# A change to a kernel

A Trainium2 kernel in raw Bass. Each change is traced through the code before it is run; then its result is given, and at the end why.

## The inputs

From the reference program:

~~~python
kernel_name = 'mk_sandwich_d1_jaxref_r8_cc53a6'
~~~

The reference program's inputs, by name, type and shape:

~~~text
L0_attn_x: float32 [1, 1024, 256]
L0_attn_w_norm: float32 [256]
L0_attn_W_in: float32 [1552, 256]
L0_attn_w_conv: float32 [512, 1, 4]
L0_attn_dt_bias: float32 [16]
L0_attn_A_log: float32 [16]
L0_attn_W_h2i: float32 [512, 16]
L0_attn_W_out: float32 [256, 512]
L0_ffn_gate_w: float32 [64, 256]
L0_ffn_e_bias: float32 [64]
L0_ffn_w1: float32 [64, 128, 256]
L0_ffn_w2: float32 [64, 256, 128]
L0_ffn_shared_up_w: float32 [512, 256]
L0_ffn_shared_down_w: float32 [256, 512]
~~~

## The kernel

This version passes the check below. Parts that the changes do not touch are left out, as marked.

~~~python
from contextlib import ExitStack
import numpy as np
import concourse.bass as bass
from concourse import mybir
P = 128
T, D = 1024, 256
NT = T // P
KD = D // P
DI, H, N, TAPS = 512, 16, 16, 4
CI = DI // P
HN = H * N
# ... lines 12 to 17 stand in the diff
SHW = 512
SC = SHW // P
PAIRS = E // 2
RING = 8
LN_EPS, RMS_EPS, SCALE = 1e-5, 1.1920929e-07, 2.5
BIG = 1e30
NSLOT = E * CAP
YB = 4
YG = 2 * TOPK
# ... lines 27 to 31 left out
AX_X = mybir.AxisListType.X
XI0, DT0, B0, C0, Z0 = 0, CI, CI + R, CI + 2 * R, CI + 3 * R
NPROJ = Z0 + CI
# ... lines 35 to 37 left out
C_KEY = C_TRI + P
C_LOW = C_KEY + NT
# ... lines 40 to 47 stand in the diff
    c[:, C_ID:C_ID + P] = np.eye(P)
    for q in range(2):
# ... lines 50 to 54 left out
    g = np.arange(NG)
    c[:, C_LOW:C_LOW + NG * NG] = (g[None, :] < g[:, None]).reshape(-1)
    c[:, C_EB:C_EB + E] = 64 * np.arange(E) + 1
# ... lines 58 to 64 stand in the diff
    y_dram = nc.dram_tensor("slot_rows", [NSLOT + P, D], F32, kind="Internal").ap()
    x_v = x.rearrange("b (i p) d -> p (b i) d", p=P)
# ... lines 67 to 69 left out
    with ExitStack() as ctx:
        def sb(name, shape, dt=F32):
            return ctx.enter_context(nc.sbuf_tensor(name, shape, dt))
        def sem(name):
# ... lines 74 to 80 stand in the diff
        xl_sb = sb("xl_sb", [P, NT, D])
        xn_sb = sb("xn_sb", [P, NT, D])
        xT_sb = sb("xT_sb", [P, KD, T])
# ... lines 84 to 94 left out
        gw_sb = sb("gw_sb", [P, KD, E])
        eb_sb = sb("eb_sb", [P, E])
        su_sb = sb("su_sb", [P, KD, SHW])
        sd_sb = sb("sd_sb", [P, SC, D])
        ch_sb = sb("ch_sb", [P, CI * TAPS + KD + 2 * R])
# ... lines 100 to 102 left out
        a_log = ch_sb[:, CI * TAPS + KD + R:CI * TAPS + KD + 2 * R]
        neg_a = sb("neg_a", [P, R])
        ring = sb("ring", [P, RING, 2, 2 * D])
        st = sb("st", [P, NT, 6])
        mv = sb("mv", [P, NT, 2])
        var = sb("var", [P, NT])
        rstd = sb("rstd", [P, NT])
# ... lines 110 to 115 stand in the diff
        y_sb = sz_flat[:, 2048:2048 + YB * D].rearrange("p (s d) -> p s d", s=YB)
        xgT = sz_flat[:, 3072:3584].rearrange("p (s n) -> p s n", s=2)
        hr = sz_flat[:, 3584:3840].rearrange("p (s c) -> p s c", s=2)
        hx = sz_flat[:, 3840:4096].rearrange("p (s c) -> p s c", s=2)
        sp_flat = sp_sb[:, :, :].rearrange("p r t -> p (r t)")
        dt_flat = dt_sb[:, :, :].rearrange("p r t -> p (r t)")
        da_flat = da_sb[:, :, :].rearrange("p r t -> p (r t)")
        b_flat = b_sb[:, :, :].rearrange("p r t -> p (r t)")
        yg = cv_sb[:, :, :].rearrange("p c t -> p (c t)")[:, 0:YG * D].rearrange("p (s d) -> p s d", s=YG)
        score = sp_flat[:, 0:512].rearrange("p (i e) -> p i e", e=E)
# ... lines 126 to 137 stand in the diff
        masked2 = b_flat[:, 544:544 + NT * (E + 2)].rearrange("p (i e) -> p i e", e=E + 2)
        top8 = b_flat[:, 1100:1100 + 8 * NT].rearrange("p (i k) -> p i k", k=8)
# ... lines 140 to 147 left out
        sel_b = sb("sel_b", [P, NT, E], BF16)
        wk = sb("wk", [P, NT, 8])
        wsum = sb("wsum", [P, NT])
# ... lines 151 to 158 left out
        fnm = sb("fnm", [P, 2])
        acc = sb("acc", [P, 2, D])
# ... lines 161 to 167 stand in the diff
        wh_loaded = sem("wh_loaded")
        wo_loaded = sem("wo_loaded")
        gw_loaded = sem("gw_loaded")
        eb_loaded = sem("eb_loaded")
        su_loaded = sem("su_loaded")
        sd_loaded = sem("sd_loaded")
        ring_loaded = [sem(f"ring_loaded{s}") for s in range(RING)]
        dve_link = sem("dve_link")
# ... lines 176 to 182 stand in the diff
        xT_in_psum = sem("xT_in_psum")
        xT_ready = sem("xT_ready")
# ... lines 185 to 199 left out
        h2i_done = sem("h2i_done")
        gated_ready = sem("gated_ready")
# ... lines 202 to 207 stand in the diff
        logits_done = sem("logits_done")
        score_ready = sem("score_ready")
        consts_b = sem("consts_b")
        sel_ready = sem("sel_ready")
# ... lines 212 to 218 left out
        up_s_done = sem("up_s_done")
        up_s_read = sem("up_s_read")
# ... lines 221 to 226 stand in the diff
        up_done = sem("up_done")
        relu_ready = sem("relu_ready")
        hid_ready = sem("hid_ready")
        down_done = sem("down_done")
        y_ready = sem("y_ready")
# ... lines 232 to 235 left out
        row_added = sem("row_added")
# ... lines 237 to 244 left out
        block = ctx.enter_context(nc.Block())
        def load_slot(sp, s, j):
# ... lines 247 to 255 stand in the diff
            sp.dma_start(wo_sb[:], w_out.rearrange("(c p) n -> p c n", p=P)).then_inc(wo_loaded, 16)
            sp.dma_start(gw_sb[:], gate_w.rearrange("(k p) n -> p k n", p=P)).then_inc(gw_loaded, 16)
            sp.dma_start(eb_sb[:], e_bias).then_inc(eb_loaded, 16)
            sp.dma_start(su_sb[:], w_su.rearrange("(k p) n -> p k n", p=P)).then_inc(su_loaded, 16)
            sp.dma_start(sd_sb[:], w_sd.rearrange("(c p) n -> p c n", p=P)).then_inc(sd_loaded, 16)
            for s in range(RING):
                load_slot(sp, s, s)
            sp.wait_ge(zrow_ready, 1)
            sp.dma_start(y_pairs[NSLOT // P, :, :], zrow[:]).then_inc(zrow_stored, 16)
            for h in range(2):
                sp.wait_ge(xf_ready, HI * (h + 1))
                sp.dma_start(xf_v[:, HI * h:HI * (h + 1), :], xn_sb[:, HI * h:HI * (h + 1), :]).then_inc(xf_stored, 16)
            with sp.Fori(0, PAIRS // RING - 1) as it:
                for q in range(RING):
# ... lines 270 to 272 left out
                    sp.dma_start(ring[:, q, :, :].rearrange("p b n -> p (b n)"),
                                 w_exp[bass.ds(it * RING + (RING + q), 1), :, :].rearrange("a p n -> (a p) n"))\
                        .then_inc(ring_loaded[q], 16)
            for q in range(RING):
                j = PAIRS - RING + q
                sp.wait_ge(y_ready, j + 1)
                sp.dma_start(y_pairs[j, :, :], y_sb[:, q % YB, :]).then_inc(y_stored[q % YB], 16)
            with sp.Fori(0, NT // 2) as it:
                for u in range(2):
                    sp.wait_ge(fin_ready, it * 2 + (u + 1))
                    sp.dma_start(out_v[:, bass.ds(it * 2 + u, 1), :], x_sb[:, bass.ds(it * 2 + u, 1), :])\
                        .then_inc(out_stored, 16)
            sp.wait_ge(out_stored, 16 * NT)
        @block.gpsimd
# ... lines 287 to 303 stand in the diff
                if j >= RING:
                    pool.wait_ge(gT_done, j - RING + 1)
                pool.indirect_dma_start(out=xg[:, j % RING, :], out_offset=None, in_=xf_dram,
                                        in_offset=bass.IndirectOffsetOnAxis(ap=tok_u[:, j:j + 1], axis=0))\
                    .then_inc(gathered[j % RING], 16)
            pool.wait_ge(slot_ready, 1)
            for s in range(YB):
                pool.wait_ge(y_stored[s], 16 * (PAIRS // YB))
            pool.wait_ge(zrow_stored, 16)
            for n in range(NT * TOPK):
                if n >= YG:
                    pool.wait_ge(row_added, n - YG + 1)
# ... lines 316 to 320 left out
        def _(act):
            a = nc.scalar
            links = [0]
            def link(ins):
# ... lines 325 to 341 stand in the diff
                                 scale=w_norm[:, k:k + 1]).then_inc(xT_ready, 1)
            def softplus_and_decay(h):
                s = slice(HT * h, HT * (h + 1))
                for r in range(R):
                    act.wait_ge(dt_read, R * h + r + 1)
                    a.activation(sp_sb[:, r, s], bank[4 + (NPROJ * h + DT0 + r) % 4][:], ACT.Abs,
                                 bias=dt_bias[:, r:r + 1]).then_inc(abs_ready, 1)
# ... lines 349 to 351 left out
                for r in range(R):
                    a.activation(sp_sb[:, r, s], sp_sb[:, r, s], ACT.Ln, bias=1.0).then_inc(sp_ready, 1)
# ... lines 354 to 362 left out
            for h in range(2):
# ... lines 364 to 373 left out
                    act.wait_ge(conv_ready, CI * h + c + 1)
                    a.activation(cv_sb[:, c, s], cv_sb[:, c, s], ACT.Silu).then_inc(xs_ready, 1)
# ... lines 376 to 394 stand in the diff
                dst = hs_sb[:, m, HT * h:HT * (h + 1)]
# ... lines 396 to 404 stand in the diff
                    a.activation(xgT[:, q % 2, :], bank[q % 2][:, 0:D], ACT.Copy)\
# ... lines 406 to 411 stand in the diff
                    a.activation(fsd[:, u:u + 1], fva[:, u:u + 1], ACT.Sqrt)\
                        .then_inc(fsd_ready, 1)
                    act.wait_ge(fnm_ready, it * 2 + (u + 1))
                    a.activation(lnf[:, u, :], acc[:, u, :], ACT.Identity, bias=fnm[:, u:u + 1],
                                 scale=frs[:, u:u + 1]).then_inc(lnf_ready, 1)
        @block.vector
        def _(dve):
            v = nc.vector
            links = [0]
            def link(ins):
# ... lines 422 to 460 stand in the diff
                link(v.tensor_scalar(cv_sb[:, c, s], xi_sb[:, c, HT * h:HT * h + HT], taps[:, c, 0:1], None, ALU.mult))
                for k in range(1, TAPS):
                    ins = v.scalar_tensor_tensor(out=cv_sb[:, c, s], in0=xi_sb[:, c, HT * h + k:HT * h + k + HT],
# ... lines 464 to 476 left out
            def scan(h, r):
                s = slice(HT * h, HT * (h + 1))
                dve.wait_ge(mean_done, R * h + r + 1)
                v.tensor_tensor(dt_sb[:, r, s], bank[R * h + r][:], dt_sb[:, r, s], ALU.mult).then_inc(mean_read, 1)
                dve.wait_ge(mean_read, R * h + r + 1)
                dve.wait_ge(b_ready, R * h + r + 1)
                link(v.tensor_tensor(b_sb[:, r, s], dt_sb[:, r, s], b_sb[:, r, s], ALU.mult))
                first = 0.0 if h == 0 else sp_sb[:, r, HT - 1:HT]
                dve.wait_ge(da_ready, R * h + r + 1)
# ... lines 486 to 494 stand in the diff
                for r in range(R):
                    step_size(h, r)
                convolve(h, CI - 1)
                for r in range(R):
# ... lines 499 to 576 stand in the diff
            pos = bank[1][:].rearrange("p (i e) -> p i e", e=E)
            link(v.scalar_tensor_tensor(out=biased, in0=pos, scalar=float(CAP), in1=sel_b[:], op0=ALU.is_lt, op1=ALU.mult))
            keep_h = biased.rearrange("p (h i) e -> p i h e", h=2)
            key_h = cst[:, C_KEY:C_KEY + NT].rearrange("p (h i) -> p i h", h=2).unsqueeze(3).to_broadcast([P, HI, 2, E])
            v.tensor_tensor(keyt, keep_h, key_h, ALU.mult).then_inc(keyt_ready, 1)
# ... lines 582 to 611 left out
            def expert_steps(it):
                for q in range(RING):
                    dve.wait_ge(relu_ready, it * RING + (q + 1))
                    v.tensor_tensor(hx[:, q % 2, :], hr[:, q % 2, :], bank[2 + q % 2][:, 0:P], ALU.mult)\
                        .then_inc(hid_ready, 1)
                    dve.wait_ge(down_done, it * RING + (q + 1))
                    if not (type(it) is int and q < YB):
                        dve.wait_ge(y_stored[q % YB], 16 * ((RING // YB) * it + q // YB))
                    v.tensor_copy(y_sb[:, q % YB, :], bank[4 + q % 2][:, 0:D]).then_inc(y_ready, 1)
                    if q % 4 == 1:
                        tile = bass.ds(it * 2 + q // 4, 1)
                        for k in range(TOPK):
                            v.scalar_tensor_tensor(
                                out=junk[:, k, :], in0=slotk[:, tile, :].rearrange("p i e -> p (i e)"),
                                scalar=slot8[:, tile, k:k + 1].rearrange("p i e -> p (i e)"),
                                in1=gatek[:, tile, :].rearrange("p i e -> p (i e)"),
                                op0=ALU.is_equal, op1=ALU.mult,
                                accum_out=wk[:, tile, k:k + 1].rearrange("p i e -> p (i e)")).then_inc(wk_done, 1)
            expert_steps(0)
            with dve.Fori(1, PAIRS // RING) as it:
                expert_steps(it)
# ... lines 633 to 642 stand in the diff
                    dve.wait_ge(fin_link, it * OWN + own[0])
                for u in range(2):
                    tile = bass.ds(it * 2 + u, 1)
# ... lines 646 to 656 stand in the diff
                    v.tensor_scalar(fva[:, u:u + 1], fmv[:, u, 1:2], LN_EPS, None, ALU.add).then_inc(fvar_ready, 1)
                    dve.wait_ge(fsd_ready, it * 2 + (u + 1))
                    step(v.reciprocal(frs[:, u:u + 1], fsd[:, u:u + 1]))
                    v.scalar_tensor_tensor(out=fnm[:, u:u + 1], in0=fmv[:, u, 0:1], scalar=-1.0, in1=frs[:, u:u + 1],
                                           op0=ALU.mult, op1=ALU.mult).then_inc(fnm_ready, 1)
                    dve.wait_ge(lnf_ready, it * 2 + (u + 1))
                    x1 = x_sb[:, tile, :].rearrange("p i d -> p (i d)")
                    v.tensor_tensor(x1, x1, lnf[:, u, :], ALU.add).then_inc(fin_ready, 1)
                assert own[0] == OWN
        @block.tensor
        def _(pe):
            t = nc.tensor
            pe.wait_ge(cst_loaded, 16)
# ... lines 670 to 683 left out
            def project(h, first, last):
                for m in range(first, last):
                    n = NPROJ * h + m
                    if n >= 4:
                        wait_left(n - 4)
                    for k in range(KD):
                        ins = t.matmul(bank[4 + n % 4][:], win_sb[:, k, P * m:P * (m + 1)],
                                       xT_sb[:, k, HT * h:HT * (h + 1)], start=(k == 0), stop=(k == KD - 1))
                    ins.then_inc(proj_done, 1)
            def means(h):
                for r in range(R):
                    for q in range(2):
                        c = 2 * r + q
                        pe.wait_ge(xs_ready, CI * h + c + 1)
                        ins = t.matmul(bank[R * h + r][:], cst[:, C_SEL + P * q:C_SEL + P * (q + 1)],
                                       cv_sb[:, c, HT * h:HT * (h + 1)], start=(q == 0), stop=(q == 1))
                    ins.then_inc(mean_done, 1)
# ... lines 701 to 715 stand in the diff
                    if h:
                        pe.wait_ge(gated_ready, c + 1)
                    for r in range(R):
                        ins = t.matmul(bank[4 + c][:], wh_sb[:, r, P * c:P * (c + 1)],
# ... lines 720 to 725 stand in the diff
                    for c in range(CI):
# ... lines 727 to 746 stand in the diff
                if n >= 2:
                    pe.wait_ge(up_s_read, n - 1)
                for k in range(KD):
                    ins = t.matmul(bank[4 + n % 2][:], su_sb[:, k, P * m:P * (m + 1)],
# ... lines 751 to 757 stand in the diff
                t.matmul(bank[1][:, E * (i + 1):E * NT].rearrange("p (i e) -> p i e", e=E), ones_b[:],
                         sel_b[:, i, :].unsqueeze(1).to_broadcast([P, rest, E]), start=False, stop=(rest == 1))
            for i in range(HI):
                ins = t.matmul(bank[2][:, 0:E], ones_b[:], sel_b[:, i, :], start=(i == 0), stop=(i == HI - 1))
            ins.then_inc(pos_done, 1)
            pe.wait_ge(keyt_ready, 1)
# ... lines 764 to 814 stand in the diff
    import concourse.bacc as bacc
# ... lines 816 to 850 left out
~~~

## The check

Each version is built for the chip and then run in the instruction-level simulator with its race detector on. The run must end, and the outputs must be finite and agree with the reference within bounds. A version can fail by a data race, a semaphore race, a deadlock, NaN or inf, wrong values, a read of memory that it has not written, or a refusal by the build. The simulator fills memory that was never written with NaN and refuses most reads of bytes that still belong to an earlier tile. The race detector takes semaphore waits and drains, with what follows from them, as order. Queue order serves between TensorE's matmuls and transposes, except in the row-tile case below; on another engine it does not order a compute instruction's write after an earlier compute instruction's read, whatever the distance. It also counts as data races, when nothing orders them, two engines on one PSUM bank and 32-partition quadrant, reads included; two matmuls from different row tiles of one tiling mode into one bank and quadrant; and two Pool instructions in which different Q7 cores both read or both write the same 16 partitions, the cores being counted from each operand's start partition. A wait on an engine's compute instruction covers its earlier compute instructions. Most reads of SBUF or PSUM bytes last written under another tensor's name are refused, padding included.

## Change 1, to the kernel above

~~~diff
--- before.py
+++ after.py
@@ -12,6 +12,8 @@
 R = HN // P
 HT = T // 2
 HI = NT // 2
+GT = 2
+NGR = NT // GT
 E, CAP, TOPK, NG, TOPG = 64, 64, 6, 8, 4
 GE = E // NG
 EI = 128
@@ -40,8 +42,7 @@
 C_EB = C_LOW + NG * NG
 C_PAIR = C_EB + E
 C_PAR = C_PAIR + PAIRS
-C_MH = C_PAR + 2
-NCONST = C_MH + 4
+NCONST = C_PAR + 2
 def constants():
     c = np.zeros((P, NCONST), np.float32)
     p = np.arange(P)
@@ -58,7 +59,6 @@
     e = p % E
     c[:, C_PAIR:C_PAIR + PAIRS] = (e[:, None] // 2) == np.arange(PAIRS)[None, :]
     c[:, C_PAR:C_PAR + 2] = (e[:, None] % 2) == np.arange(2)[None, :]
-    c[:, C_MH:C_MH + 4] = -0.5
     return c
 def program(nc, x, consts, w_in, chan, w_h2i, w_out, gate_w, e_bias, w_exp, w_su, w_sd, out):
     xf_dram = nc.dram_tensor("xf_rows", [T, D], F32, kind="Internal").ap()
@@ -74,7 +74,6 @@
             return ctx.enter_context(nc.semaphore(name))
         cst = sb("cst", [P, NCONST])
         ident = cst[:, C_ID:C_ID + P]
-        minus_half = cst[:, C_MH:C_MH + 4]
         ones_b = sb("ones_b", [P, P], BF16)
         tri_b = sb("tri_b", [P, P], BF16)
         x_sb = sb("x_sb", [P, NT, D])
@@ -110,6 +109,8 @@
         nmr = sb("nmr", [P, NT])
         msq = sb("msq", [P, NT])
         rms = sb("rms", [P, NT])
+        std = sb("std", [P, NT])
+        warm = sb("warm", [P, 3])
         hs_sb = xi_sb[:, :, 0:T]
         sz_flat = sz_sb[:, :, :].rearrange("p c t -> p (c t)")
         xg = sz_flat[:, 0:2048].rearrange("p (s d) -> p s d", s=RING)
@@ -126,12 +127,12 @@
         biased = sp_flat[:, 512:1024].rearrange("p (i e) -> p i e", e=E)
         slotk = sp_flat[:, 1024:1536].rearrange("p (i e) -> p i e", e=E)
         gatek = sp_flat[:, 1536:2048].rearrange("p (i e) -> p i e", e=E)
-        t4 = [dt_flat[:, 256 * n:256 * n + 256].rearrange("p (g m) -> p g m", m=4) for n in range(2)]
-        t2 = [dt_flat[:, 512 + 128 * n:640 + 128 * n].rearrange("p (g m) -> p g m", m=2) for n in range(4)]
-        g1 = [dt_flat[:, 1024 + 64 * n:1088 + 64 * n] for n in range(5)]
-        gmask = dt_flat[:, 1408:1472]
-        cmp_a = da_flat[:, 0:512]
-        cmp_b = da_flat[:, 512:1024]
+        t4 = [dt_flat[:, 128 * n:128 * n + 128].rearrange("p (g m) -> p g m", m=4) for n in range(2)]
+        t2 = [dt_flat[:, 512 + 64 * n:576 + 64 * n].rearrange("p (g m) -> p g m", m=2) for n in range(4)]
+        g1 = [dt_flat[:, 1024 + 32 * n:1056 + 32 * n] for n in range(5)]
+        gmask = dt_flat[:, 1408:1440]
+        cmp_a = da_flat[:, 0:256]
+        cmp_b = da_flat[:, 512:768]
         picked = da_flat[:, 1024:1536].rearrange("p (i e) -> p i e", e=E)
         keyt = da_flat[:, 1536:2048].rearrange("p (i h e) -> p i h e", i=HI, h=2)
         masked = b_flat[:, 0:NT * (E + 2)].rearrange("p (i e) -> p i e", e=E + 2)
@@ -161,7 +162,7 @@
         lnf = sb("lnf", [P, 2, D])
         zrow = sb("zrow", [P, D])
         bank = [ctx.enter_context(nc.psum_tensor(f"bank{n}", [P, 512], F32)) for n in range(8)]
-        x_loaded = [sem(f"x_loaded{h}") for h in range(2)]
+        x_loaded = [sem(f"x_loaded{g}") for g in range(NGR)]
         cst_loaded = sem("cst_loaded")
         win_loaded = sem("win_loaded")
         ch_loaded = sem("ch_loaded")
@@ -176,7 +177,7 @@
         act_link = sem("act_link")
         pads_zeroed = sem("pads_zeroed")
         var_ready = sem("var_ready")
-        pow_done = sem("pow_done")
+        std_ready = sem("std_ready")
         nmr_ready = sem("nmr_ready")
         ln_ready = sem("ln_ready")
         xn_ready = sem("xn_ready")
@@ -202,6 +203,7 @@
         mix_done = sem("mix_done")
         mix_read = sem("mix_read")
         xf_ready = sem("xf_ready")
+        x1_ready = sem("x1_ready")
         xf_stored = sem("xf_stored")
         xfT_in_psum = sem("xfT_in_psum")
         xfT_ready = sem("xfT_ready")
@@ -221,6 +223,7 @@
         hs_ready = sem("hs_ready")
         down_s_done = sem("down_s_done")
         shared_ready = sem("shared_ready")
+        warm_zeroed = sem("warm_zeroed")
         gathered = [sem(f"gathered{s}") for s in range(RING)]
         gT_done = sem("gT_done")
         gT_ready = sem("gT_ready")
@@ -247,9 +250,10 @@
             sp.dma_start(ring[:, s, :, :].rearrange("p b n -> p (b n)"), w_exp[j, :, :]).then_inc(ring_loaded[s], 16)
         @block.sync
         def _(sp):
-            sp.dma_start(x_sb[:, 0:HI, :], x_v[:, 0:HI, :]).then_inc(x_loaded[0], 16)
-            sp.dma_start(cst[:], consts).then_inc(cst_loaded, 16)
-            sp.dma_start(x_sb[:, HI:NT, :], x_v[:, HI:NT, :]).then_inc(x_loaded[1], 16)
+            for g in range(NGR):
+                sp.dma_start(x_sb[:, GT * g:GT * (g + 1), :], x_v[:, GT * g:GT * (g + 1), :]).then_inc(x_loaded[g], 16)
+                if g == 1:
+                    sp.dma_start(cst[:], consts).then_inc(cst_loaded, 16)
             sp.dma_start(ch_sb[:], chan).then_inc(ch_loaded, 16)
             sp.dma_start(win_sb[:], w_in.rearrange("(k p) n -> p k n", p=P)).then_inc(win_loaded, 16)
             sp.dma_start(wh_sb[:], w_h2i.rearrange("(r p) n -> p r n", p=P)).then_inc(wh_loaded, 16)
@@ -287,17 +291,16 @@
         def _(pool):
             g = nc.gpsimd
             g.memset(xi_sb[:, :, 0:TAPS - 1], 0.0).then_inc(pads_zeroed, 1)
+            g.memset(warm[:, 0:1], 0.0).then_inc(warm_zeroed, 1)
             g.memset(ones_b[:], 1.0).then_inc(consts_b, 1)
             g.memset(zrow[:], 0.0).then_inc(zrow_ready, 1)
             pool.wait_ge(cst_loaded, 16)
             g.tensor_copy(tri_b[:], cst[:, C_TRI:C_TRI + P]).then_inc(consts_b, 1)
-            steps = [(var, rstd, h) for h in range(2)] + [(msq, rms, h) for h in range(2)]
-            for h in range(2):
-                steps += [(var, rstd, h), (var, rstd, h)]
-            for n, (src, dst, h) in enumerate(steps):
-                pool.wait_ge(var_ready, n + 1)
-                g.tensor_tensor(out=dst[:, HI * h:HI * (h + 1)], in0=src[:, HI * h:HI * (h + 1)],
-                                in1=minus_half, op=ALU.pow).then_inc(pow_done, 1)
+            for g in range(NGR):
+                pool.wait_ge(ln_ready, NT + GT * (g + 1))
+                gs = slice(GT * g, GT * (g + 1))
+                nc.gpsimd.tensor_tensor(out=x_sb[:, gs, :], in0=x_sb[:, gs, :], in1=xl_sb[:, gs, :], op=ALU.add)\
+                    .then_inc(x1_ready, 1)
             pool.wait_ge(tok_ready, 1)
             pool.wait_ge(xf_stored, 32)
             for j in range(PAIRS):
@@ -325,17 +328,28 @@
                 links[0] += 1
                 ins.then_inc(act_link, 1)
                 act.wait_ge(act_link, links[0])
-            act.wait_ge(ch_loaded, 16)
-            link(a.activation(neg_a[:], a_log, ACT.Exp))
-            link(a.mul(neg_a[:], neg_a[:], -1.0))
-            def normalise(dst, src, i):
-                a.activation(dst[:, i, :], src[:, i, :], ACT.Identity, bias=nmr[:, i:i + 1],
-                             scale=rstd[:, i:i + 1]).then_inc(ln_ready, 1)
+            roots = [0]
+            act.wait_ge(warm_zeroed, 1)
+            def root(src, g):
+                roots[0] += 1
+                act.wait_ge(var_ready, roots[0])
+                a.activation(std[:, GT * g:GT * (g + 1)], src[:, GT * g:GT * (g + 1)], ACT.Sqrt).then_inc(std_ready, 1)
+            def normalise(dst, src, g, n, ready):
+                act.wait_ge(nmr_ready, n)
+                for i in range(GT * g, GT * (g + 1)):
+                    a.activation(dst[:, i, :], src[:, i, :], ACT.Identity, bias=nmr[:, i:i + 1],
+                                 scale=rstd[:, i:i + 1]).then_inc(ready, 1)
+            root(var, 0)
+            for g in range(NGR):
+                normalise(xl_sb, x_sb, g, g + 1, ln_ready)
+                if g + 1 < NGR:
+                    root(var, g + 1)
+                root(msq, g)
             for h in range(2):
-                act.wait_ge(nmr_ready, h + 1)
-                for i in range(HI * h, HI * (h + 1)):
-                    normalise(xl_sb, x_sb, i)
-            for h in range(2):
+                if h == 1:
+                    act.wait_ge(ch_loaded, 16)
+                    link(a.activation(neg_a[:], a_log, ACT.Exp))
+                    link(a.mul(neg_a[:], neg_a[:], -1.0))
                 for k in range(KD):
                     act.wait_ge(xT_in_psum, KD * h + k + 1)
                     a.activation(xT_sb[:, k, HT * h:HT * (h + 1)], bank[KD * h + k][:], ACT.Copy,
@@ -376,19 +390,23 @@
                 for c in range(CI):
                     leave(h, Z0 + c, sz_sb[:, c, s], z_ready, ACT.Silu)
             for h in range(2):
-                act.wait_ge(nmr_ready, 2 + 2 * h + 1)
-                for i in range(HI * h, HI * (h + 1)):
-                    normalise(xl_sb, xn_sb, i)
-                act.wait_ge(nmr_ready, 2 + 2 * h + 2)
-                for i in range(HI * h, HI * (h + 1)):
-                    a.activation(xn_sb[:, i, :], x_sb[:, i, :], ACT.Identity, bias=nmr[:, i:i + 1],
-                                 scale=rstd[:, i:i + 1]).then_inc(xf_ready, 1)
+                ga, gb = 2 * h, 2 * h + 1
+                n = NGR + 2 * ga
+                root(var, ga)
+                normalise(xl_sb, xn_sb, ga, n + 1, ln_ready)
+                root(var, gb)
+                root(var, ga)
+                normalise(xl_sb, xn_sb, gb, n + 2, ln_ready)
+                normalise(xn_sb, x_sb, ga, n + 3, xf_ready)
+                root(var, gb)
+                normalise(xn_sb, x_sb, gb, n + 4, xf_ready)
+                a.activation(warm[:, 1 + h:2 + h], warm[:, 0:1], ACT.Sigmoid)
                 for k in range(KD):
                     act.wait_ge(xfT_in_psum, KD * h + k + 1)
-                    a.activation(xT_sb[:, k, HT * h:HT * (h + 1)], bank[4 + KD * h + k][:], ACT.Copy)\
-                        .then_inc(xfT_ready, 1)
-            act.wait_ge(logits_done, 1)
-            a.activation(score, bank[0][:].rearrange("p (i e) -> p i e", e=E), ACT.Sigmoid).then_inc(score_ready, 1)
+                    a.activation(xT_sb[:, k, HT * h:HT * (h + 1)], bank[4 + k][:], ACT.Copy).then_inc(xfT_ready, 1)
+                act.wait_ge(logits_done, h + 1)
+                a.activation(score[:, HI * h:HI * (h + 1), :], bank[6][:, 0:HI * E].rearrange("p (i e) -> p i e", e=E),
+                             ACT.Sigmoid).then_inc(score_ready, 1)
             for n in range(2 * SC):
                 m, h = n % SC, n // SC
                 act.wait_ge(up_s_done, n + 1)
@@ -396,9 +414,6 @@
                 a.activation(dst, bank[4 + n % 2][:], ACT.Relu).then_inc(up_s_read, 1)
                 act.wait_ge(up_s_read, n + 1)
                 a.activation(dst, dst, ACT.Square).then_inc(hs_ready, 1)
-            for i in range(NT):
-                act.wait_ge(down_s_done, i + 1)
-                a.activation(xl_sb[:, i, :], bank[6 + i % 2][:, 0:D], ACT.Copy).then_inc(shared_ready, 1)
             with act.Fori(0, PAIRS // RING) as it:
                 for q in range(RING):
                     act.wait_ge(gT_done, it * RING + (q + 1))
@@ -406,6 +421,9 @@
                         .then_inc(gT_ready, 1)
                     act.wait_ge(up_done, it * RING + (q + 1))
                     a.activation(hr[:, q % 2, :], bank[2 + q % 2][:, 0:P], ACT.Relu).then_inc(relu_ready, 1)
+            for i in range(NT):
+                act.wait_ge(down_s_done, i + 1)
+                a.activation(xl_sb[:, i, :], bank[6 + i % 2][:, 0:D], ACT.Copy).then_inc(shared_ready, 1)
             with act.Fori(0, NT // 2) as it:
                 for u in range(2):
                     act.wait_ge(fvar_ready, it * 2 + (u + 1))
@@ -422,39 +440,52 @@
                 links[0] += 1
                 ins.then_inc(dve_link, 1)
                 dve.wait_ge(dve_link, links[0])
-            powers = [0]
-            def stats(buf, i):
-                link(v.bn_stats(st[:, i, :], buf[:, i, :]))
-                link(v.bn_aggr(mv[:, i, :], st[:, i, :]))
-            def ask_rstd(h):
-                s = slice(HI * h, HI * (h + 1))
+            def stats(buf, g):
+                tiles = range(GT * g, GT * (g + 1))
+                for i in tiles:
+                    ins = v.bn_stats(st[:, i, :], buf[:, i, :])
+                link(ins)
+                for i in tiles:
+                    ins = v.bn_aggr(mv[:, i, :], st[:, i, :])
+                link(ins)
+                s = slice(GT * g, GT * (g + 1))
                 v.tensor_scalar(var[:, s], mv[:, s, 1], LN_EPS, None, ALU.add).then_inc(var_ready, 1)
-                powers[0] += 1
-            def shift(h):
-                s = slice(HI * h, HI * (h + 1))
+            roots = [0]
+            def shift(g):
+                s = slice(GT * g, GT * (g + 1))
+                roots[0] += 1
+                dve.wait_ge(std_ready, roots[0])
+                link(v.reciprocal(rstd[:, s], std[:, s]))
                 v.scalar_tensor_tensor(out=nmr[:, s], in0=mv[:, s, 0], scalar=-1.0, in1=rstd[:, s],
                                        op0=ALU.mult, op1=ALU.mult).then_inc(nmr_ready, 1)
-            for h in range(2):
-                dve.wait_ge(x_loaded[h], 16)
-                for i in range(HI * h, HI * (h + 1)):
-                    stats(x_sb, i)
-                ask_rstd(h)
-            for h in range(2):
-                dve.wait_ge(pow_done, h + 1)
-                shift(h)
-            for h in range(2):
-                s = slice(HI * h, HI * (h + 1))
-                for i in range(HI * h, HI * (h + 1)):
+            def mean_square(g):
+                s = slice(GT * g, GT * (g + 1))
+                for i in range(GT * g, GT * (g + 1)):
                     dve.wait_ge(ln_ready, i + 1)
-                    link(v.scalar_tensor_tensor(out=xn_sb[:, i, :], in0=xl_sb[:, i, :], scalar=1.0 / D,
-                                                in1=xl_sb[:, i, :], op0=ALU.mult, op1=ALU.mult,
-                                                accum_out=msq[:, i:i + 1]))
+                    ins = v.scalar_tensor_tensor(out=xn_sb[:, i, :], in0=xl_sb[:, i, :], scalar=1.0 / D,
+                                                 in1=xl_sb[:, i, :], op0=ALU.mult, op1=ALU.mult,
+                                                 accum_out=msq[:, i:i + 1])
+                link(ins)
                 v.tensor_scalar(msq[:, s], msq[:, s], RMS_EPS, None, ALU.add).then_inc(var_ready, 1)
-            for h in range(2):
-                dve.wait_ge(pow_done, 2 + h + 1)
-                for i in range(HI * h, HI * (h + 1)):
+            def rms_norm(g):
+                s = slice(GT * g, GT * (g + 1))
+                roots[0] += 1
+                dve.wait_ge(std_ready, roots[0])
+                link(v.reciprocal(rms[:, s], std[:, s]))
+                for i in range(GT * g, GT * (g + 1)):
                     v.tensor_scalar(xn_sb[:, i, :], xl_sb[:, i, :], rms[:, i:i + 1], None, ALU.mult)\
                         .then_inc(xn_ready, 1)
+            dve.wait_ge(x_loaded[0], 16)
+            stats(x_sb, 0)
+            for g in range(NGR):
+                shift(g)
+                if g:
+                    rms_norm(g - 1)
+                if g + 1 < NGR:
+                    dve.wait_ge(x_loaded[g + 1], 16)
+                    stats(x_sb, g + 1)
+                mean_square(g)
+            rms_norm(NGR - 1)
             def convolve(h, c):
                 s = slice(HT * h, HT * (h + 1))
                 dve.wait_ge(xi_ready, CI * h + c + 1)
@@ -486,9 +517,7 @@
                 link(v.tensor_tensor_scan(sp_sb[:, r, s], da_sb[:, r, s], b_sb[:, r, s], first, ALU.mult, ALU.add))
                 dve.wait_ge(c_ready, R * h + r + 1)
                 v.tensor_tensor(c_sb[:, r, s], sp_sb[:, r, s], c_sb[:, r, s], ALU.mult).then_inc(hc_ready, 1)
-            dve.wait_ge(ch_loaded, 16)
-            dve.wait_ge(pads_zeroed, 1)
-            for h in range(2):
+            def take_steps(h):
                 s = slice(HT * h, HT * (h + 1))
                 for c in range(CI - 1):
                     convolve(h, c)
@@ -499,78 +528,95 @@
                     dve.wait_ge(sp_ready, R * h + r + 1)
                     dve.wait_ge(dt_read, R * h + r + 1)
                     v.tensor_tensor(dt_sb[:, r, s], dt_sb[:, r, s], sp_sb[:, r, s], ALU.add).then_inc(dt_ready, 1)
+            dve.wait_ge(ch_loaded, 16)
+            dve.wait_ge(pads_zeroed, 1)
+            for h in range(2):
+                take_steps(h)
+                for r in range(R):
                     dve.wait_ge(dt_ready, R * h + r + 1)
-                for r in range(R):
                     dve.wait_ge(da_ready, R * h + r + 1)
                     scan(h, r)
-            for h in range(2):
+            def gate(h):
                 s = slice(HT * h, HT * (h + 1))
                 for c in range(CI):
                     dve.wait_ge(h2i_done, CI * h + c + 1)
                     dve.wait_ge(z_ready, CI * h + c + 1)
                     v.tensor_tensor(cv_sb[:, c, s], bank[4 + c][:], sz_sb[:, c, s], ALU.mult).then_inc(gated_ready, 1)
-                for i in range(HI * h, HI * (h + 1)):
+            def mixed(g):
+                for i in range(GT * g, GT * (g + 1)):
                     dve.wait_ge(mix_done, i + 1)
                     v.tensor_tensor(xn_sb[:, i, :], bank[i % HI][:, 0:D], xl_sb[:, i, :], ALU.add)\
                         .then_inc(mix_read, 1)
-                    dve.wait_ge(mix_read, i + 1)
-                    stats(xn_sb, i)
-                ask_rstd(h)
-                dve.wait_ge(pow_done, 4 + 2 * h + 1)
-                shift(h)
-                for i in range(HI * h, HI * (h + 1)):
-                    dve.wait_ge(ln_ready, NT + i + 1)
-                    link(v.tensor_tensor(x_sb[:, i, :], x_sb[:, i, :], xl_sb[:, i, :], ALU.add))
-                    stats(x_sb, i)
-                ask_rstd(h)
-                dve.wait_ge(pow_done, 4 + 2 * h + 2)
-                shift(h)
+                dve.wait_ge(mix_read, GT * (g + 1))
+                stats(xn_sb, g)
+            def x1_stats(g):
+                dve.wait_ge(x1_ready, g + 1)
+                stats(x_sb, g)
+            def layer_norms(h):
+                ga, gb = 2 * h, 2 * h + 1
+                mixed(ga)
+                shift(ga)
+                mixed(gb)
+                x1_stats(ga)
+                shift(gb)
+                shift(ga)
+                x1_stats(gb)
+                shift(gb)
             def flat(ap):
                 return ap.rearrange("p i e -> p (i e)")
-            def over(ap, n, m):
-                return ap.unsqueeze(2).to_broadcast([P, n, m])
-            dve.wait_ge(eb_loaded, 16)
-            dve.wait_ge(score_ready, 1)
-            link(v.tensor_tensor(biased, score, eb_sb[:].unsqueeze(1).to_broadcast([P, NT, E]), ALU.add))
-            grp = flat(biased).rearrange("p (g m) -> p g m", m=GE)
-            v.tensor_tensor(t4[0], grp[:, :, 0:4], grp[:, :, 4:8], ALU.max)
-            link(v.tensor_tensor(t4[1], grp[:, :, 0:4], grp[:, :, 4:8], ALU.min))
             def merge(first, low_first, last, low_last, hi, tmp, lo, sec):
                 v.tensor_tensor(hi, first, last, ALU.max)
                 v.tensor_tensor(tmp, first, last, ALU.min)
                 link(v.tensor_tensor(lo, low_first, low_last, ALU.max))
                 link(v.tensor_tensor(sec, tmp, lo, ALU.max))
-            merge(t4[0][:, :, 0:2], t4[1][:, :, 0:2], t4[0][:, :, 2:4], t4[1][:, :, 2:4], t2[0], t2[1], t2[2], t2[3])
-            merge(t2[0][:, :, 0], t2[3][:, :, 0], t2[0][:, :, 1], t2[3][:, :, 1], g1[0], g1[1], g1[2], g1[3])
-            link(v.tensor_tensor(g1[4], g1[0], g1[3], ALU.add))
-            gs = g1[4].rearrange("p (i g) -> p i g", g=NG)
-            cmp4 = [c.rearrange("p (i g o) -> p i g o", g=NG, o=NG) for c in (cmp_a, cmp_b)]
-            other = gs.unsqueeze(2).to_broadcast([P, NT, NG, NG])
-            own = gs.unsqueeze(3).to_broadcast([P, NT, NG, NG])
-            low = cst[:, C_LOW:C_LOW + NG * NG].unsqueeze(1).to_broadcast([P, NT, NG * NG])
-            v.tensor_tensor(cmp4[0], other, own, ALU.is_gt)
-            link(v.tensor_tensor(cmp4[1], other, own, ALU.is_equal))
-            cb = cmp_b.rearrange("p (i x) -> p i x", i=NT)
-            link(v.tensor_tensor(cb, cb, low, ALU.mult))
-            link(v.tensor_tensor(cmp_a, cmp_a, cmp_b, ALU.add))
-            link(v.tensor_reduce(gmask, cmp_a.rearrange("p (g o) -> p g o", o=NG), AX_X, ALU.add))
-            link(v.tensor_scalar(gmask, gmask, float(TOPG), -BIG, ALU.is_ge, ALU.mult))
-            v.memset(masked[:, :, E:E + 2], BIG)
-            link(v.tensor_tensor(masked[:, :, 0:E].rearrange("p i (g m) -> p i g m", m=GE),
-                                 biased.rearrange("p i (g m) -> p i g m", m=GE),
-                                 gmask.rearrange("p (i g) -> p i g", g=NG).unsqueeze(3).to_broadcast([P, NT, NG, GE]),
-                                 ALU.add))
-            for i in range(NT):
-                ins = v.max(top8[:, i, :], masked[:, i, :])
-            link(ins)
-            for i in range(NT):
-                ins = v.match_replace(out=masked2[:, i, :], in_to_replace=top8[:, i, :], in_values=masked[:, i, :],
-                                      imm_value=-2.0 * BIG)
-            link(ins)
-            v.tensor_tensor(sel_b[:], masked[:, :, 0:E], masked2[:, :, 0:E], ALU.not_equal).then_inc(sel_ready, 1)
-            dve.wait_ge(sel_ready, 1)
-            link(v.tensor_tensor(picked, score, sel_b[:], ALU.mult))
-            link(v.tensor_reduce(wsum[:], picked, AX_X, ALU.add))
+            def route(h):
+                s = slice(HI * h, HI * (h + 1))
+                dve.wait_ge(score_ready, h + 1)
+                link(v.tensor_tensor(biased[:, s, :], score[:, s, :], eb_sb[:].unsqueeze(1).to_broadcast([P, HI, E]),
+                                     ALU.add))
+                grp = flat(biased[:, s, :]).rearrange("p (g m) -> p g m", m=GE)
+                v.tensor_tensor(t4[0], grp[:, :, 0:4], grp[:, :, 4:8], ALU.max)
+                link(v.tensor_tensor(t4[1], grp[:, :, 0:4], grp[:, :, 4:8], ALU.min))
+                merge(t4[0][:, :, 0:2], t4[1][:, :, 0:2], t4[0][:, :, 2:4], t4[1][:, :, 2:4],
+                      t2[0], t2[1], t2[2], t2[3])
+                merge(t2[0][:, :, 0], t2[3][:, :, 0], t2[0][:, :, 1], t2[3][:, :, 1], g1[0], g1[1], g1[2], g1[3])
+                link(v.tensor_tensor(g1[4], g1[0], g1[3], ALU.add))
+                gs = g1[4].rearrange("p (i g) -> p i g", g=NG)
+                cmp4 = [c.rearrange("p (i g o) -> p i g o", g=NG, o=NG) for c in (cmp_a, cmp_b)]
+                other = gs.unsqueeze(2).to_broadcast([P, HI, NG, NG])
+                own = gs.unsqueeze(3).to_broadcast([P, HI, NG, NG])
+                low = cst[:, C_LOW:C_LOW + NG * NG].unsqueeze(1).to_broadcast([P, HI, NG * NG])
+                v.tensor_tensor(cmp4[0], other, own, ALU.is_gt)
+                link(v.tensor_tensor(cmp4[1], other, own, ALU.is_equal))
+                cb = cmp_b.rearrange("p (i x) -> p i x", i=HI)
+                link(v.tensor_tensor(cb, cb, low, ALU.mult))
+                link(v.tensor_tensor(cmp_a, cmp_a, cmp_b, ALU.add))
+                link(v.tensor_reduce(gmask, cmp_a.rearrange("p (g o) -> p g o", o=NG), AX_X, ALU.add))
+                link(v.tensor_scalar(gmask, gmask, float(TOPG), -BIG, ALU.is_ge, ALU.mult))
+                v.memset(masked[:, s, E:E + 2], BIG)
+                link(v.tensor_tensor(masked[:, s, 0:E].rearrange("p i (g m) -> p i g m", m=GE),
+                                     biased[:, s, :].rearrange("p i (g m) -> p i g m", m=GE),
+                                     gmask.rearrange("p (i g) -> p i g", g=NG).unsqueeze(3)
+                                     .to_broadcast([P, HI, NG, GE]), ALU.add))
+                for i in range(HI * h, HI * (h + 1)):
+                    ins = v.max(top8[:, i, :], masked[:, i, :])
+                link(ins)
+                for i in range(HI * h, HI * (h + 1)):
+                    ins = v.match_replace(out=masked2[:, i, :], in_to_replace=top8[:, i, :], in_values=masked[:, i, :],
+                                          imm_value=-2.0 * BIG)
+                link(ins)
+                v.tensor_tensor(sel_b[:, s, :], masked[:, s, 0:E], masked2[:, s, 0:E], ALU.not_equal)\
+                    .then_inc(sel_ready, 1)
+                dve.wait_ge(sel_ready, h + 1)
+                link(v.tensor_tensor(picked[:, s, :], score[:, s, :], sel_b[:, s, :], ALU.mult))
+                link(v.tensor_reduce(wsum[:, s], picked[:, s, :], AX_X, ALU.add))
+            gate(0)
+            layer_norms(0)
+            gate(1)
+            dve.wait_ge(eb_loaded, 16)
+            route(0)
+            layer_norms(1)
+            route(1)
             link(v.tensor_scalar(wsum[:], wsum[:], 1e-20, None, ALU.add))
             link(v.reciprocal(norm[:], wsum[:]))
             dve.wait_ge(pos_done, 1)
@@ -633,10 +679,9 @@
             dve.wait_ge(wk_done, NT * TOPK)
             link(v.scalar_tensor_tensor(out=wk[:, :, 0:TOPK], in0=wk[:, :, 0:TOPK], scalar=SCALE,
                                         in1=norm[:].unsqueeze(2).to_broadcast([P, NT, TOPK]), op0=ALU.mult, op1=ALU.mult))
-            dve.wait_ge(shared_ready, NT)
             with dve.Fori(0, NT // 2) as it:
                 own = [0]
-                OWN = 6
+                OWN = 8
                 def step(ins):
                     own[0] += 1
                     ins.then_inc(fin_link, 1)
@@ -646,11 +691,16 @@
                     for k in range(TOPK):
                         q = u * TOPK + k
                         dve.wait_ge(yg_loaded[q], it * 16 + 16)
-                        before = acc[:, u, :] if k else xl_sb[:, tile, :].rearrange("p i d -> p (i d)")
-                        v.scalar_tensor_tensor(out=acc[:, u, :], in0=yg[:, q, :],
-                                               scalar=wk[:, tile, k:k + 1].rearrange("p i e -> p (i e)"), in1=before,
-                                               op0=ALU.mult, op1=ALU.add).then_inc(row_added, 1)
+                        w = wk[:, tile, k:k + 1].rearrange("p i e -> p (i e)")
+                        if k == 0:
+                            v.tensor_scalar(acc[:, u, :], yg[:, q, :], w, None, ALU.mult).then_inc(row_added, 1)
+                        else:
+                            v.scalar_tensor_tensor(out=acc[:, u, :], in0=yg[:, q, :], scalar=w, in1=acc[:, u, :],
+                                                   op0=ALU.mult, op1=ALU.add).then_inc(row_added, 1)
                         dve.wait_ge(row_added, it * YG + (q + 1))
+                    dve.wait_ge(shared_ready, it * 2 + (u + 1))
+                    step(v.tensor_tensor(acc[:, u, :], acc[:, u, :], xl_sb[:, tile, :].rearrange("p i d -> p (i d)"),
+                                         ALU.add))
                     step(v.bn_stats(fst[:, u, :], acc[:, u, :]))
                     v.memset(junk[:, u, 0:1], 0.0)
                     step(v.bn_aggr(fmv[:, u, :], fst[:, u, :]))
@@ -701,15 +751,32 @@
             pe.wait_ge(win_loaded, 16)
             pe.wait_ge(xT_ready, KD)
             project(0, 0, NPROJ)
+            means(0)
             pe.wait_ge(xT_ready, 2 * KD)
-            project(1, 0, B0)
-            means(0)
-            project(1, B0, NPROJ)
+            project(1, 0, NPROJ)
             means(1)
             pe.wait_ge(wh_loaded, 16)
             pe.wait_ge(wo_loaded, 16)
             for n in range(2 * NPROJ - 4, 2 * NPROJ):
                 wait_left(n)
+            def transpose_and_score(h):
+                for g in range(2 * h, 2 * h + 2):
+                    pe.wait_ge(xf_ready, GT * (g + 1))
+                    for k in range(KD):
+                        for i in range(GT * g, GT * (g + 1)):
+                            ins = t.transpose(bank[4 + k][:, P * (i % HI):P * (i % HI + 1)],
+                                              xn_sb[:, i, P * k:P * (k + 1)], ident)
+                        if g % 2:
+                            ins.then_inc(xfT_in_psum, 1)
+                pe.wait_ge(xfT_ready, KD * (h + 1))
+                if h:
+                    pe.wait_ge(score_ready, h)
+                for i in range(HI * h, HI * (h + 1)):
+                    for k in range(KD):
+                        ins = t.matmul(bank[6][:, E * (i % HI):E * (i % HI + 1)], xT_sb[:, k, P * i:P * (i + 1)],
+                                       gw_sb[:, k, :], start=(k == 0), stop=(k == KD - 1))
+                ins.then_inc(logits_done, 1)
+            pe.wait_ge(gw_loaded, 16)
             for h in range(2):
                 pe.wait_ge(hc_ready, R * (h + 1))
                 for c in range(CI):
@@ -720,6 +787,8 @@
                                        c_sb[:, r, HT * h:HT * (h + 1)], start=(r == 0), stop=(r == R - 1))
                     ins.then_inc(h2i_done, 1)
                 pe.wait_ge(gated_ready, CI * (h + 1))
+                if h:
+                    transpose_and_score(0)
                 for i in range(HI * h, HI * (h + 1)):
                     if h:
                         pe.wait_ge(mix_read, i - HI + 1)
@@ -727,20 +796,7 @@
                         ins = t.matmul(bank[i % HI][:, 0:D], cv_sb[:, c, P * i:P * (i + 1)], wo_sb[:, c, :],
                                        start=(c == 0), stop=(c == CI - 1))
                     ins.then_inc(mix_done, 1)
-            for h in range(2):
-                pe.wait_ge(xf_ready, HI * (h + 1))
-                for k in range(KD):
-                    for i in range(HI):
-                        ins = t.transpose(bank[4 + KD * h + k][:, P * i:P * (i + 1)],
-                                          xn_sb[:, HI * h + i, P * k:P * (k + 1)], ident)
-                    ins.then_inc(xfT_in_psum, 1)
-            pe.wait_ge(gw_loaded, 16)
-            pe.wait_ge(xfT_ready, 2 * KD)
-            for i in range(NT):
-                for k in range(KD):
-                    ins = t.matmul(bank[0][:, E * i:E * (i + 1)], xT_sb[:, k, P * i:P * (i + 1)], gw_sb[:, k, :],
-                                   start=(k == 0), stop=(k == KD - 1))
-            ins.then_inc(logits_done, 1)
+            transpose_and_score(1)
             pe.wait_ge(su_loaded, 16)
             for n in range(2 * SC):
                 m, h = n % SC, n // SC
@@ -751,7 +807,7 @@
                                    xT_sb[:, k, HT * h:HT * (h + 1)], start=(k == 0), stop=(k == KD - 1))
                 ins.then_inc(up_s_done, 1)
             pe.wait_ge(consts_b, 2)
-            pe.wait_ge(sel_ready, 1)
+            pe.wait_ge(sel_ready, 2)
             t.matmul(bank[1][:], tri_b[:], sel_b[:].rearrange("p i e -> p (i e)"), start=True, stop=False)
             for i in range(NT - 1):
                 rest = NT - 1 - i
@@ -764,51 +820,62 @@
             for i in range(HI):
                 ins = t.transpose(bank[3][:, P * i:P * (i + 1)], keyt[:, i, :, :].rearrange("p h e -> p (h e)"), ident)
             ins.then_inc(keys_in_psum, 1)
-            def shared_down(first, last):
-                pe.wait_ge(sd_loaded, 16)
-                for i in range(first, last):
-                    pe.wait_ge(hs_ready, SC * (i // HI + 1))
-                    if i >= 2:
-                        pe.wait_ge(shared_ready, i - 1)
-                    for m in range(SC):
-                        ins = t.matmul(bank[6 + i % 2][:, 0:D], hs_sb[:, m, P * i:P * (i + 1)], sd_sb[:, m, :],
-                                       start=(m == 0), stop=(m == SC - 1))
-                    ins.then_inc(down_s_done, 1)
-            shared_down(0, HI)
             pe.wait_ge(ltab_ready, 1)
             t.matmul(bank[3][:, 0:PAIRS], ltab.rearrange("p b c -> p (b c)"), cst[:, C_PAIR:C_PAIR + PAIRS],
                      start=True, stop=True).then_inc(tokens_done, 1)
-            shared_down(HI, NT)
-            def expert_steps(it):
+            def transpose_slots(it, q):
+                s = q % 2
+                pe.wait_ge(gathered[q], it * 16 + 16)
+                if not (type(it) is int and it * RING + q < 2):
+                    pe.wait_ge(gT_ready, it * RING + (q - 1))
+                for k in range(KD):
+                    ins = t.transpose(bank[s][:, P * k:P * (k + 1)], xg[:, q, P * k:P * (k + 1)], ident)
+                ins.then_inc(gT_done, 1)
+            def up(it, q):
+                s = q % 2
+                pe.wait_ge(ring_loaded[q], it * 16 + 16)
+                pe.wait_ge(gT_ready, it * RING + (q + 1))
+                if not (type(it) is int and it * RING + q < 2):
+                    pe.wait_ge(hid_ready, it * RING + (q - 1))
+                for b in range(2):
+                    for k in range(KD):
+                        ins = t.matmul(bank[2 + s][:, CAP * b:CAP * (b + 1)], ring[:, q, b, P * k:P * (k + 1)],
+                                       xgT[:, s, P * k + CAP * b:P * k + CAP * (b + 1)],
+                                       start=(k == 0), stop=(k == KD - 1))
+                ins.then_inc(up_done, 1)
+            def down(q, j):
+                s = q % 2
+                pe.wait_ge(hid_ready, j + 1)
+                if not (type(j) is int and j < 2):
+                    pe.wait_ge(y_ready, j - 1)
+                for b in range(2):
+                    ins = t.matmul(bank[4 + s][CAP * b:CAP * (b + 1), 0:D], hx[:, s, CAP * b:CAP * (b + 1)],
+                                   ring[:, q, b, D:2 * D], start=True, stop=True)
+                ins.then_inc(down_done, 1)
+            def expert_steps(it, last=False):
                 for q in range(RING):
-                    early = type(it) is int and q < 2
-                    s = q % 2
-                    pe.wait_ge(gathered[q], it * 16 + 16)
-                    if not early:
-                        pe.wait_ge(gT_ready, it * RING + (q - 1))
-                    for k in range(KD):
-                        ins = t.transpose(bank[s][:, P * k:P * (k + 1)], xg[:, q, P * k:P * (k + 1)], ident)
-                    ins.then_inc(gT_done, 1)
-                    pe.wait_ge(ring_loaded[q], it * 16 + 16)
-                    pe.wait_ge(gT_ready, it * RING + (q + 1))
-                    if not early:
-                        pe.wait_ge(hid_ready, it * RING + (q - 1))
-                    for b in range(2):
-                        for k in range(KD):
-                            ins = t.matmul(bank[2 + s][:, CAP * b:CAP * (b + 1)], ring[:, q, b, P * k:P * (k + 1)],
-                                           xgT[:, s, P * k + CAP * b:P * k + CAP * (b + 1)],
-                                           start=(k == 0), stop=(k == KD - 1))
-                    ins.then_inc(up_done, 1)
-                    pe.wait_ge(hid_ready, it * RING + (q + 1))
-                    if not early:
-                        pe.wait_ge(y_ready, it * RING + (q - 1))
-                    for b in range(2):
-                        ins = t.matmul(bank[4 + s][CAP * b:CAP * (b + 1), 0:D], hx[:, s, CAP * b:CAP * (b + 1)],
-                                       ring[:, q, b, D:2 * D], start=True, stop=True)
-                    ins.then_inc(down_done, 1)
+                    if q + 1 < RING:
+                        transpose_slots(it, q + 1)
+                    elif not last:
+                        transpose_slots(it + 1, 0)
+                    up(it, q)
+                    if q or type(it) is not int or it:
+                        down((q - 1) % RING, it * RING + (q - 1))
+            transpose_slots(0, 0)
             expert_steps(0)
-            with pe.Fori(1, PAIRS // RING) as it:
+            with pe.Fori(1, PAIRS // RING - 1) as it:
                 expert_steps(it)
+            expert_steps(PAIRS // RING - 1, last=True)
+            down(RING - 1, PAIRS - 1)
+            pe.wait_ge(sd_loaded, 16)
+            for i in range(NT):
+                pe.wait_ge(hs_ready, SC * (i // HI + 1))
+                if i >= 2:
+                    pe.wait_ge(shared_ready, i - 1)
+                for m in range(SC):
+                    ins = t.matmul(bank[6 + i % 2][:, 0:D], hs_sb[:, m, P * i:P * (i + 1)], sd_sb[:, m, :],
+                                   start=(m == 0), stop=(m == SC - 1))
+                ins.then_inc(down_s_done, 1)
 def kernel(L0_attn_x, L0_attn_w_norm, L0_attn_W_in, L0_attn_w_conv, L0_attn_dt_bias, L0_attn_A_log, L0_attn_W_h2i,
            L0_attn_W_out, L0_ffn_gate_w, L0_ffn_e_bias, L0_ffn_w1, L0_ffn_w2, L0_ffn_shared_up_w,
            L0_ffn_shared_down_w):
~~~

### Trace

1. Hunks in order.
- Constants: `GT = 2`, `NGR = 4`; the -0.5 columns leave `cst`, so `NCONST = C_PAR + 2`.
- Buffers: `std` [P,8] and `warm` [P,3] added; the routing scratch in `dt_flat` and `da_flat` is halved.
- Semaphores: `x_loaded` becomes four; `pow_done` becomes `std_ready`; `x1_ready` and `warm_zeroed` are new.
- Sync: x arrives in four pieces, `cst` after the second, then `ch_sb`.
- Pool: the pow steps go; four adds into `x_sb` come; `warm` gets a memset.
- ACT: square roots on ACT, the `ch_loaded` wait and `neg_a` move, second layer norms reordered, sigmoid per half from bank 6, shared copy after the experts.
- DVE: group statistics, `route(h)` per half, the final loop adds `xl_sb` last.
- PE: `project`/`means` order, `transpose_and_score(h)`, a skewed expert pipeline, shared down at the end.

2. First-phase root counts. ACT issues `root(var,0)` #1, var1 #2, msq0 #3, var2 #4, msq1 #5, var3 #6, msq2 #7, msq3 #8. DVE raises `var_ready` for stats0 #1, stats1 #2, mean_square0 #3, stats2 #4, mean_square1 #5, stats3 #6, mean_square2 #7, mean_square3 #8. DVE consumes with shift0 #1, shift1 #2, rms0 #3, shift2 #4, rms1 #5, shift3 #6, rms2 #7, rms3 #8. Each side matches. Does `root(msq, g)` overwrite `std` still being read? `link(v.reciprocal(rstd...))` completes before `nmr_ready`, which ACT awaited. This closes.

3. Second phase, h=0. `n = 4`; `nmr_ready` goes 5 (ga), 6 (gb), 7 (ga), 8 (gb), which ACT awaits as n+1 to n+4. Roots 9 to 12 pair with mixed(ga), mixed(gb), x1_stats(ga), x1_stats(gb), and the shifts take them in the order 9, 10, 11, 12. Can the second `shift(ga)` overwrite `rstd` under the first normalise? It waits for `std_ready` 11, and root 11 is queued on ACT after that normalise; a wait on an engine's compute instruction covers its earlier compute instructions. For h=1, `n = 8`, with the same pattern.

4. Pool adds. `pool.wait_ge(ln_ready, NT + GT * (g + 1))` gives 10, 12, 14, 16. `ln_ready` rises 8 times in the first phase and then by two per group, so `xl_sb` is ready. SBUF add on Pool is legal, and each core stays in its own 16 partitions. `g` is rebound to an integer, but the add says `nc.gpsimd.tensor_tensor` and the printed lines after it say `pool.`; lines 316 to 320 are left out. DVE's `x1_stats` waits for `x1_ready`.

5. The moved ACT wait. The old ACT program began with `act.wait_ge(ch_loaded, 16)`. The new one has it only inside `if h == 1:`. The loop body for h=0 is:
`act.wait_ge(xT_in_psum, KD * h + k + 1)`
then `a.activation(xT_sb[...], bank[KD * h + k][:], ACT.Copy, scale=w_norm[:, k:k + 1])`.
Where does `w_norm` live? Its definition is among lines 100 to 102, left out, but `ch_sb` has `CI * TAPS + KD + 2 * R` columns: taps take `CI * TAPS`, `a_log` takes the last R after an offset of `CI * TAPS + KD + R`, `dt_bias` is [P,R], and the remaining KD columns fit `w_norm[:, k:k + 1]` for k under KD. No other printed load supplies a KD-wide per-channel weight. So the operand is in `ch_sb`, written by `sp.dma_start(ch_sb[:], chan).then_inc(ch_loaded, 16)`.

6. Does another path order that DMA before the h=0 copies? `xT_in_psum` 1 comes from PE, whose transposes need `xn_ready` of groups 0 and 1. DVE's `rms_norm(0)` and `rms_norm(1)` follow waits on `x_loaded[0]`, `x_loaded[1]`, `x_loaded[2]` and ACT roots. DVE's own `dve.wait_ge(ch_loaded, 16)` stands after `rms_norm(NGR - 1)` and after the function definitions, so it orders `convolve`, not these copies. PE's printed waits are `cst_loaded` first, and `win_loaded` just before `xT_ready`, after the transposes that raise `xT_in_psum`. ACT's `warm_zeroed` comes from Pool before its `cst_loaded` wait. The PE lines 670 to 683 are left out; a `ch_loaded` wait there would close the path, but PE uses nothing in `ch_sb` in any printed line.

7. Could queue order help? `ch_sb` is issued after all four x pieces on the same Sync queue, so completion of an x piece cannot imply it. The Trainium skill's DMA page says completion is not FIFO per issuing engine and that the ordering available is the full semaphore count. The read of `w_norm[:, 0:1]` and `w_norm[:, 1:2]` at h=0 is therefore unordered with the DMA's write. By time the small DMA probably lands before the transposes finish, so data may be right, but nothing orders it. This is a fault by the race rule.

8. Does the later `softplus_and_decay` reuse have the same gap? `dt_bias` and `neg_a` are used after the h==1 wait on the same queue, and `neg_a` is linked. Those are covered.

9. PE banks. `h2i` for h=1 writes banks 4 to 7, PE waits for `gated_ready` 8, then `transpose_and_score(0)` uses banks 4, 5 and 6: DVE's reads are done. For h=1, bank 6 waits for `score_ready` 1, and banks 4 and 5 were released by `xfT_ready` 2. No conflict.

10. Deadlock over the new order? DVE runs gate(0), layer_norms(0), gate(1), route(0), layer_norms(1), route(1). PE's mix for h=1 follows the score of half 0, which needs only gate(1) and the first norms. ACT's sigmoid 0 needs `logits_done` 1 and precedes `root(var,2)`. The chain moves forward.

11. Route scratch. `t4`, `t2`, `g1`, `cmp_a` of route(1) overwrite those of route(0); every last reader there sits before a `link`. Half of 8 groups by 4 tiles by 4 is 128 columns, 32 for `g1`, 256 for `cmp_a`; these match the slices.

12. Experts. At it=0: transpose 0; q=0 transposes 1, ups 0; q=1 transposes 2 (`gT_ready` 1), ups 1, downs 0. In the loop q=0 downs slot 7, j=8·it-1. At the last trip the transpose of the next trip is skipped and `down(7, 31)` closes. ACT's order gT, relu is served. The final loop's steps are 4 per tile, 8 per trip, equal to `OWN = 8`.

13. Weighing. The counts, banks and pipeline close. One access remains open: the h=0 read of `w_norm` without the `ch_loaded` wait, unordered on every schedule by the printed waits. It should be reported as a race between the DMA write and the ACT read, ahead of any NaN, since the bytes most likely arrive in time. Only an unseen PE wait would undo this.

Verdict before the run: it fails with a data race (chance of passing: 9 in 100).

### Result

The version failed with a data race.

~~~text
RaceCondition: Single-core race (core 0)
READ(ch_sb) without proper synchronization with prior op WRITE(ch_sb) that updates ch_loaded to 16, but this READ only waited on ch_loaded >= 0. The prior op is SDMA packets on HWDGE queue of SP (qSPDynamicHW) engines 0,1,2,3,4,5,6,7,8,9,10,11,12,13,14,15 (#5 on engine 0).
Prior Instruction I-57 :  SP DMACopy out=[dt.float32@ch_sb_set:[[22, 128], [1, 22]]] in=[dt.float32@in_chan_set:[[22, 128], [1, 22]]] queue=qSPDynamicHW mode=Copy oob_is_err=True cce_op=AluOpType.bypass single_packet=False ant_dge_precooked=True  update:S[ch_loaded]+=16
Current Instruction I-616 : ACT Activation wait:S[xT_in_psum]>=1 out=[dt.float32@xT_sb_set:[[2048, 128], [1, 512]]] in=[dt.float32@bank0_set:[[512, 128], [1, 512]], 0, dt.float32@ch_sb_set+16:[[22, 128], [1, 1]], 0] func=ActivationFunctionType.Copy  update:S[xT_ready]++1
~~~

## Trying a fix

Step 5 of the trace found this fault: I-616, waiting only for `xT_in_psum` 1, reads `w_norm` at `ch_sb+16` while I-57's `ch_loaded` 16 is unawaited. The column is CI * TAPS. ACT needs that wait before its h=0 copies; `neg_a` can stay at h=1.

~~~diff
--- before.py
+++ after.py
@@ -346,7 +346,7 @@
                     root(var, g + 1)
                 root(msq, g)
+            act.wait_ge(ch_loaded, 16)
             for h in range(2):
                 if h == 1:
-                    act.wait_ge(ch_loaded, 16)
                     link(a.activation(neg_a[:], a_log, ACT.Exp))
                     link(a.mul(neg_a[:], neg_a[:], -1.0))
~~~

Both halves' scale reads now follow the full count of 16 on `ch_loaded`, and the later `dt_bias` and `neg_a` uses stay covered. The wait adds no semaphore, count or buffer, and its DMA depends on no engine, so it cannot deadlock. What remains is a second fault in the reordered norms, routing or skewed experts, hidden by the early stop; the printed counts there close, which leaves mainly the left-out lines as a risk. Chance of passing: 83 in 100.

The patched version passed the check.

The run confirms that the full `ch_loaded` count before the h=0 copies closes the race, and it exposed no second fault; the patched version was not run on a chip. The patch cures the fault with the one wait those reads need. It gives up only the start of the h=0 copies ahead of the `chan` load, which was the fault itself; the square roots, the groups and the later place of `neg_a` stay.

## Why change 1 failed

The rule is that a DMA's data is known to have landed only once its full completion count has arrived; it comes from the Trainium skill's DMA page, which step 7 uses. Before the change the wait for that count at the head of the ACT program protected these reads. A chip could be harmed too: nothing makes the scale arrive before the read, although an early DMA could hide it. Whether a chip gives wrong output was not tried.

The trace in hindsight. Step 5 decided it, with 6 and 7 ruling out another order. In step 11 the words "Half of 8 groups by 4 tiles by 4 is 128 columns" are loose: the product 8 × 4 × 4 is itself 128, which is one half's share and matches the slice width.

Step 5 inferred the place of `w_norm` from left-out lines; the message's offset confirms it. Step 6 left open a `ch_loaded` wait in the hidden PE lines; the message settles that no such order reached ACT. The doubt in step 4 about the rebound `g` on Pool is settled for the build and the simulator by the patched version, which leaves the Pool program as it was and passes.

To carry over. When a semaphore wait is moved later or into one trip of a loop, list every operand from that DMA's buffer read between the old and the new place, the scale and bias columns of a packed buffer included.
